# Reuse of shared SBUF scratch between the query and key bf16 splits, in the software-pipelined attention and MoE kernel

A Trainium2 kernel in raw Bass, reviewed for correctness before it was run.

## The reference

~~~python
import numpy as np
import jax
import jax.numpy as jnp
def _softmax(x, axis=-1):
    return jax.nn.softmax(x, axis=axis)
def _gelu(x):
    return jax.nn.gelu(x, approximate=True)
def _silu(x):
    return jax.nn.silu(x)
def _sigmoid(x):
    return jax.nn.sigmoid(x)
def _layernorm(x, axis=-1, eps=1e-05):
    m = jnp.mean(x, axis=axis, keepdims=True)
    v = jnp.var(x, axis=axis, keepdims=True)
    return (x - m) / jnp.sqrt(v + eps)
def _scatter_add(tgt, idx, src, axis=0):
    return tgt.at[idx].add(src)
def _segment_sum(src, seg, n):
    return jax.ops.segment_sum(src, seg, n)
kernel_name = 'mk_seq_preln_d1_jaxref_r8_823598'
def setup_inputs(seed: int=0):
    np.random.seed(seed)
    _w = jnp.asarray
    def _L0_attn_setup():
        import jax, jax.numpy as jnp
        import numpy as np
        B, S, D = (2, 256, 128)
        N_HEADS, N_KV_HEADS = (16, 4)
        HEAD_DIM = D // N_HEADS
        KV_GROUPS = N_HEADS // N_KV_HEADS
        ROPE_BASE = 10000.0
        def _apply_rope(t, cos, sin):
            t1, t2 = jnp.split(t, 2, axis=-1)
            return jnp.concatenate([t1 * cos - t2 * sin, t1 * sin + t2 * cos], axis=-1)
        key = jax.random.key(seed)
        ks = jax.random.split(key, 5)
        s = 0.02
        return {'x': jax.random.normal(ks[0], (B, S, D), dtype=jnp.float32), 'wq': jax.random.normal(ks[1], (D, D), dtype=jnp.float32) * s, 'wk': jax.random.normal(ks[2], (D, N_KV_HEADS * HEAD_DIM), dtype=jnp.float32) * s, 'wv': jax.random.normal(ks[3], (D, N_KV_HEADS * HEAD_DIM), dtype=jnp.float32) * s, 'wo': jax.random.normal(ks[4], (D, D), dtype=jnp.float32) * s}
    _L0_attn_in = _L0_attn_setup()
    def _L0_ffn_setup():
        import jax, jax.numpy as jnp
        import numpy as np
        B, S, H, E, K, I = (1, 64, 128, 16, 4, 128)
        ALPHA, LIMIT = (1.702, 7.0)
        key = jax.random.key(seed)
        ks = jax.random.split(key, 7)
        return {'hidden_states': jax.random.normal(ks[0], (B, S, H), jnp.float32), 'router_w': jax.random.normal(ks[1], (H, E), jnp.float32) * 0.02, 'router_b': jax.random.normal(ks[2], (E,), jnp.float32) * 0.02, 'gate_up_proj': jax.random.normal(ks[3], (E, H, 2 * I), jnp.float32) * 0.02, 'gate_up_bias': jax.random.normal(ks[4], (E, 2 * I), jnp.float32) * 0.02, 'down_proj': jax.random.normal(ks[5], (E, I, H), jnp.float32) * 0.02, 'down_bias': jax.random.normal(ks[6], (E, H), jnp.float32) * 0.02}
    _L0_ffn_in = _L0_ffn_setup()
    _d = {'L0_attn_x': _L0_attn_in['x'], 'L0_attn_wq': _L0_attn_in['wq'], 'L0_attn_wk': _L0_attn_in['wk'], 'L0_attn_wv': _L0_attn_in['wv'], 'L0_attn_wo': _L0_attn_in['wo'], 'L0_ffn_router_w': _L0_ffn_in['router_w'], 'L0_ffn_router_b': _L0_ffn_in['router_b'], 'L0_ffn_gate_up_proj': _L0_ffn_in['gate_up_proj'], 'L0_ffn_gate_up_bias': _L0_ffn_in['gate_up_bias'], 'L0_ffn_down_proj': _L0_ffn_in['down_proj'], 'L0_ffn_down_bias': _L0_ffn_in['down_bias']}
    _x0 = _d['L0_attn_x']
    _d['L0_attn_x'] = jax.random.normal(jax.random.fold_in(jax.random.key(seed), 1), (8, 512, 128), dtype=_x0.dtype)
    del _x0
    return _d
def reference(L0_attn_x, L0_attn_wq, L0_attn_wk, L0_attn_wv, L0_attn_wo, L0_ffn_router_w, L0_ffn_router_b, L0_ffn_gate_up_proj, L0_ffn_gate_up_bias, L0_ffn_down_proj, L0_ffn_down_bias):
    def _L0_attn_ref(x, wq, wk, wv, wo):
        import jax, jax.numpy as jnp
        import numpy as np
        B, S, D = (2, 256, 128)
        N_HEADS, N_KV_HEADS = (16, 4)
        HEAD_DIM = D // N_HEADS
        KV_GROUPS = N_HEADS // N_KV_HEADS
        ROPE_BASE = 10000.0
        def _apply_rope(t, cos, sin):
            t1, t2 = jnp.split(t, 2, axis=-1)
            return jnp.concatenate([t1 * cos - t2 * sin, t1 * sin + t2 * cos], axis=-1)
        Bx, Sx, Dx = x.shape
        q = (x @ wq).reshape(Bx, Sx, N_HEADS, HEAD_DIM)
        k = (x @ wk).reshape(Bx, Sx, N_KV_HEADS, HEAD_DIM)
        v = (x @ wv).reshape(Bx, Sx, N_KV_HEADS, HEAD_DIM)
        half = HEAD_DIM // 2
        inv_freq = 1.0 / ROPE_BASE ** (jnp.arange(0, half, dtype=jnp.float32) / half)
        pos = jnp.arange(Sx, dtype=jnp.float32)
        ang = pos[:, None] * inv_freq[None, :]
        cos = jnp.cos(ang)[:, None, :]
        sin = jnp.sin(ang)[:, None, :]
        q = _apply_rope(q, cos, sin)
        k = _apply_rope(k, cos, sin)
        k = jnp.broadcast_to(k[:, :, None, :, :], (Bx, Sx, KV_GROUPS, N_KV_HEADS, HEAD_DIM)).reshape(Bx, Sx, N_HEADS, HEAD_DIM)
        v = jnp.broadcast_to(v[:, :, None, :, :], (Bx, Sx, KV_GROUPS, N_KV_HEADS, HEAD_DIM)).reshape(Bx, Sx, N_HEADS, HEAD_DIM)
        scale = 1.0 / jnp.sqrt(jnp.float32(HEAD_DIM))
        scores = jnp.einsum('bshd,bthd->bhst', q, k) * scale
        causal = jnp.tril(jnp.ones((Sx, Sx), dtype=bool))
        scores = jnp.where(causal[None, None, :, :], scores, jnp.float32(-jnp.inf))
        attn = jax.nn.softmax(scores, axis=-1)
        out = jnp.einsum('bhst,bthd->bshd', attn, v).reshape(Bx, Sx, Dx)
        return out @ wo
    def _L0_ffn_ref(hidden_states, router_w, router_b, gate_up_proj, gate_up_bias, down_proj, down_bias):
        import jax, jax.numpy as jnp
        import numpy as np
        B, S, H, E, K, I = (1, 64, 128, 16, 4, 128)
        ALPHA, LIMIT = (1.702, 7.0)
        b, s, h = hidden_states.shape
        x = hidden_states.reshape(-1, h)
        logits = x @ router_w + router_b
        topv, topi = jax.lax.top_k(logits, K)
        topw = jax.nn.softmax(topv, axis=-1)
        one_hot = (topi[..., None] == jnp.arange(E)).astype(topw.dtype)
        scores = jnp.einsum('tk,tke->te', topw, one_hot)
        gu = jnp.einsum('th,ehf->tef', x, gate_up_proj) + gate_up_bias
        gate = jnp.minimum(gu[..., ::2], LIMIT)
        up = jnp.clip(gu[..., 1::2], -LIMIT, LIMIT)
        glu = gate * jax.nn.sigmoid(gate * ALPHA)
        act = (up + 1.0) * glu
        expert_out = jnp.einsum('tei,eih->teh', act, down_proj) + down_bias
        out = jnp.einsum('te,teh->th', scores, expert_out)
        return out.reshape(b, s, h)
    x = L0_attn_x
    x = x + _L0_attn_ref(_layernorm(x, axis=-1), L0_attn_wq, L0_attn_wk, L0_attn_wv, L0_attn_wo)
    x = x + _L0_ffn_ref(_layernorm(x, axis=-1), L0_ffn_router_w, L0_ffn_router_b, L0_ffn_gate_up_proj, L0_ffn_gate_up_bias, L0_ffn_down_proj, L0_ffn_down_bias)
    return x
_drawn_inputs = setup_inputs
def setup_inputs(seed=0):
    import zlib
    import numpy as np
    out = dict(_drawn_inputs(seed))
    spreads = {}
    factors = {'L0_attn_wq': 8.0,
     'L0_attn_wk': 8.0,
     'L0_attn_wv': 8.0,
     'L0_attn_wo': 8.0,
     'L0_ffn_router_w': 3.801,
     'L0_ffn_router_b': 8.0,
     'L0_ffn_gate_up_proj': 4.154,
     'L0_ffn_gate_up_bias': 8.0,
     'L0_ffn_down_proj': 4.079,
     'L0_ffn_down_bias': 5.573}
    for name, (base, spread) in spreads.items():
        noise = np.random.default_rng([zlib.crc32(name.encode()), seed]).standard_normal(out[name].shape)
        drawn = base * np.exp(spread * noise) if base else spread * noise
        out[name] = jnp.asarray(drawn.astype(out[name].dtype))
    for name, factor in factors.items():
        out[name] = (out[name] * factor).astype(out[name].dtype)
    return out
~~~

## The kernel before

This version failed with a data race:

~~~text
RaceCondition: Single-core race (core 0)
WRITE(left) without proper synchronization with prior op READ(left) which is DVE instruction #31, but this WRITE is only synchronized with DVE instructions through #30.
Prior Instruction I-5586 : DVE TensorTensor wait:S[part_b]>=1 out=[dt.bfloat16@qparts_set+1024:[[1536, 128], [1, 512]]] in=[dt.float32@left_set:[[512, 128], [1, 512]], dt.bfloat16@qparts_set+512:[[1536, 128], [1, 512]]] op=AluOpType.subtract  update:S[part_c]++1
Current Instruction I-5588 : DVE TensorTensor wait:S[part_a]>=2 out=[dt.float32@left_set:[[512, 32], [1, 512]]] in=[dt.float32@rope_set:[[512, 32], [1, 512]], dt.bfloat16@kparts_set:[[1536, 32], [1, 512]]] op=AluOpType.subtract  update:S[part_r]++1
~~~

~~~python
from contextlib import ExitStack
import numpy as np
import concourse.bass as bass
from concourse import mybir
ALU = mybir.AluOpType
ACT = mybir.ActivationFunctionType
F32 = mybir.dt.float32
BF16 = mybir.dt.bfloat16
AX_X = mybir.AxisListType.X
P = 128
B, S, D = 8, 512, 128
NH, NKV, HD = 16, 4, 8
E, TOPK, FF = 16, 4, 128
NT = S // P
NG = NH // NKV
EPS = 1e-5
ALPHA, LIMIT = 1.702, 7.0
NEG = -1.0e30
BIG = 3.0e38
Q_PART = (0, 0, 0, 1, 1, 2)
K_PART = (0, 1, 2, 0, 1, 0)
NR = len(Q_PART)
STACK = NR * HD
NU = NG * NT * 2
NV = NG * NT
NM = NG * 11
RING = 8
LAG = 4
M_SLOT0 = 5
JOBS = (("v", "m"), ("oT0", "tail"), ("xT", "p"), ("oT1", "tail"), ("mB", "m_prev"), ("q", "p"), ("oT2", "tail"), ("qr", "p"),
        ("oT3", "tail"), ("k", "p"), ("onT", "tail"), ("kr", "p"), ("y", "tail"), ("x2", "tail"), ("mA", "m"), ("lg", "tail"),
        ("rT", "tail"), ("bias", "tail"))
def stages(n):
    return {"e": 1 <= n <= B, "e_prev": 2 <= n <= B + 1, "m": 0 <= n < B, "m_prev": 1 <= n <= B, "p": n < B - 1, "tail": n >= 2}
def jobs_of(n):
    return [name for name, stage in JOBS if stages(n)[stage]]
class Step:
    def __init__(self, t, par, like):
        self.t, self.par = t, par
        has = stages(like)
        self.e, self.e_prev, self.m, self.m_prev, self.p, self.tail = (has[k] for k in ("e", "e_prev", "m", "m_prev", "p", "tail"))
        self.jobs = jobs_of(like)
        before = sum(len(jobs_of(n)) for n in range(-1, min(like, 2)))
        self.before = before + len(JOBS) * (t - 2) if 2 <= like <= B - 2 else before + sum(len(jobs_of(n)) for n in range(2, like))
    def filled(self, job):
        return self.before + self.jobs.index(job) + 1
    def free(self, job):
        return self.before + self.jobs.index(job)
def m_slot(m):
    return M_SLOT0 + m * NU // NM
def v_slot(n):
    return 2 * n + LAG
def m_unit(m):
    g, k = divmod(m, 11)
    if k == 0:
        return 0, NG * g, 4
    if k < 3:
        return 1, NG * g + 2 * (k - 1), 2
    return (2, NG * g + k - 3, 1) if k < 7 else (3, NG * g + k - 7, 1)
def m_units_of(st, u):
    before = [(m, st.t - 1, 1 - st.par) for m in range(NM) if m_slot(m) == u + NU and st.m_prev]
    return before + [(m, st.t, st.par) for m in range(NM) if m_slot(m) == u and st.m]
def values_of(st, u):
    before = [(n, st.t - 2, st.par) for n in range(NV) if v_slot(n) == u + NU and st.e_prev]
    return before + [(n, st.t - 1, 1 - st.par) for n in range(NV) if v_slot(n) == u and st.e]
def build(nc, x, wq, wk, wv, wo, router_w, router_b, gate_up, gate_up_b, down, down_b, cos_q, sin_q, cos_k, sin_k, out):
    with ExitStack() as ctx:
        def sb(name, shape, dt=F32):
            return ctx.enter_context(nc.sbuf_tensor(name, shape, dt))
        def sem(name):
            return ctx.enter_context(nc.semaphore(name))
        X = sb("X", [P, B * NT, D])
        x2T = sb("x2T", [P, B * S])
        route = sb("route", [P, B * NT, E])
        ident = sb("ident", [P, P])
        ident_bf = sb("ident_bf", [P, P], BF16)
        mask = sb("mask", [P, 4, P], BF16)
        wq_raw, wk_raw = sb("wq_raw", [P, NH * HD]), sb("wk_raw", [P, NKV * HD])
        wq_p, wq_r = sb("wq_p", [P, HD, NH]), sb("wq_r", [P, HD, NH])
        wk_p, wk_r = sb("wk_p", [P, HD, NKV]), sb("wk_r", [P, HD, NKV])
        wv_s, wo_s = sb("wv_s", [P, NKV * HD]), sb("wo_s", [P, D])
        rw_s, rb_s = sb("rw_s", [P, E]), sb("rb_s", [P, E])
        cosq_s, sinq_s = sb("cosq_s", [P, S]), sb("sinq_s", [P, S])
        cosk_s, sink_s = sb("cosk_s", [NKV * HD, S]), sb("sink_s", [NKV * HD, S])
        gu_s = sb("gu_s", [P, E, 2 * FF])
        dn_s = sb("dn_s", [P, E, D])
        dnb_s = sb("dnb_s", [E, D])
        gub_s = sb("gub_s", [P, E, 2])
        gate_b, up_b = sb("gate_b", [P, E]), sb("up_b", [P, E])
        mhalf, limit = sb("mhalf", [P, NT]), sb("limit", [P, 1])
        stats, mv, veps, rstd = sb("stats", [P, NT, 6]), sb("mv", [P, NT, 2]), sb("veps", [P, NT]), sb("rstd", [P, NT])
        xn, xT = sb("xn", [P, NT, D]), sb("xT", [P, S])
        rope_c, rope_s, rope, left = sb("rope_c", [P, S]), sb("rope_s", [P, S]), sb("rope", [P, S]), sb("left", [P, S])
        qparts = sb("qparts", [P, 3, S], BF16)
        kparts = sb("kparts", [NKV * HD, 3, S], BF16)
        Qs = [sb(f"Qs{i}", [P, NH, S], BF16) for i in range(2)]
        Ks = [sb(f"Ks{i}", [P, NKV, S], BF16) for i in range(2)]
        Km = [sb(f"Km{i}", [P, NKV, S], BF16) for i in range(2)]
        Vs = [sb(f"Vs{i}", [P, NT, NKV, 32]) for i in range(2)]
        probs = sb("probs", [P, RING, 2, S])
        negmax = sb("negmax", [P, NT, NH])
        mparts = [sb(f"mparts{i}", [NH // 2, 2, S], BF16) for i in range(2)]
        oT = [sb(f"oT{i}", [P, NG, S]) for i in range(2)]
        rden, on = sb("rden", [P, NT, NH]), sb("on", [P, NT, D])
        onT = sb("onT", [P, S])
        x1 = sb("x1", [P, NT, D])
        stats2, mv2, veps2, rstd2 = sb("stats2", [P, NT, 6]), sb("mv2", [P, NT, 2]), sb("veps2", [P, NT]), sb("rstd2", [P, NT])
        x2n, x2s = sb("x2n", [P, NT, D]), sb("x2s", [P, S])
        lg, top, first4, cut = sb("lg", [P, NT, 24]), sb("top", [P, NT, 8]), sb("first4", [P, NT, 8]), sb("cut", [P, NT, 24])
        ldiff, lexp, chosen, lsum, lrec = (sb(n, [P, NT, k]) for n, k in (("ldiff", E), ("lexp", E), ("chosen", E), ("lsum", 1), ("lrec", 1)))
        wsel, rt = sb("wsel", [P, NT, E]), sb("rt", [P, NT, E])
        rtT = left[0:E, :]
        ps_e = ctx.enter_context(nc.psum_tensor("ps_e", [P, 2, 2, S], F32))
        ps_m = ctx.enter_context(nc.psum_tensor("ps_m", [P, 2, S], F32))
        ps_o = ctx.enter_context(nc.psum_tensor("ps_o", [P, S], F32))
        ps_x = ctx.enter_context(nc.psum_tensor("ps_x", [P, S], F32))
        q_dram = nc.dram_tensor("q_dram", [2, NR, P, S], BF16, kind="Internal").ap()
        k_dram = nc.dram_tensor("k_dram", [2, NR, NKV * HD, S], BF16, kind="Internal").ap()
        x_first, x_rest, w_in, moe_in, const_rdy = sem("x_first"), sem("x_rest"), sem("w_in"), sem("moe_in"), sem("const_rdy")
        init, perm, zero_v, biases = sem("init"), sem("perm"), sem("zero_v"), sem("biases")
        zero_g = sem("zero_g")
        st_done, mv_done, ve_done, rs_done, xn_done = (sem(n) for n in ("st_done", "mv_done", "ve_done", "rs_done", "xn_done"))
        x_fill, x_read = sem("x_fill"), sem("x_read")
        rope_add = sem("rope_add")
        part_a, part_r, part_b, part_c = sem("part_a"), sem("part_r"), sem("part_b"), sem("part_c")
        q_spill, k_spill = sem("q_spill"), sem("k_spill")
        stack_in = sem("stack_in")
        mx_mm, mx_red = sem("mx_mm"), sem("mx_red")
        mh_done, ml_done, m_in = sem("mh_done"), sem("ml_done"), sem("m_in")
        sc_mm, exp_done, causal = sem("sc_mm"), sem("exp_done"), sem("causal")
        pv_mm, o_ev = sem("pv_mm"), sem("o_ev")
        rden_done = sem("rden_done")
        st2_done, mv2_done, ve2_done, rs2_done, x2n_done = (sem(n) for n in ("st2_done", "mv2_done", "ve2_done", "rs2_done", "x2n_done"))
        x2_kept, top_done, first_done, diff_done, lexp_done = (sem(n) for n in ("x2_kept", "top_done", "first_done", "diff_done", "lexp_done"))
        cut_done, chosen_done, wsel_done, lsum_done, lrec_done, rt_done, rt_kept = (
            sem(n) for n in ("cut_done", "chosen_done", "wsel_done", "lsum_done", "lrec_done", "rt_done", "rt_kept"))
        def wait(eng, s, value):
            if not isinstance(value, int) or value > 0:
                eng.wait_ge(s, value)
        def tiles(t):
            return bass.ds(t * NT, NT)
        def steps(eng, step):
            for t in (-1, 0, 1):
                step(Step(t, t % 2, t))
            with eng.Fori(2, 5, 2) as t:
                step(Step(t, 0, 2))
                step(Step(t + 1, 1, 3))
            for t in range(B - 2, B + 2):
                step(Step(t, t % 2, t))
        gate_mm, up_mm = sem("gate_mm"), sem("up_mm")
        relu_done, v_done, act_done, down_mm, acc_done = (sem(n) for n in ("relu_done", "v_done", "act_done", "down_mm", "acc_done"))
        glu_done, rc_done, out_done = sem("glu_done"), sem("rc_done"), sem("out_done")
        rc, acc = sb("rc", [P, NT, E]), x1
        def ps_gate(e):
            return ps_e[:, e % 2, 0, :]
        def ps_up(e):
            return ps_e[:, e % 2, 1, :]
        def ps_down(e):
            return ps_m[:, e % 2, :]
        def relu_s(e):
            return probs[:, e % 2, 0, :]
        def glu_s(e):
            return probs[:, e % 2, 1, :]
        def v_s(e):
            return probs[:, 2 + e % 2, 0, :]
        def act_s(e):
            return probs[:, 4 + e % 2, 0, :]
        def pe_experts(pe):
            mm = nc.tensor.matmul
            pe.sem_inc(down_mm, 2)
            pe.wait_ge(x2_kept, B)
            pe.wait_ge(exp_done, NU * B)
            def down(c, e):
                pe.wait_ge(act_done, E * c + e + 3)
                pe.wait_ge(acc_done, E * c + e + 1)
                for i in range(NT):
                    last = mm(ps_down(e)[:, D * i:D * (i + 1)], act_s(e)[:, P * i:P * (i + 1)], dn_s[:, e, :], start=True, stop=True)
                last.then_inc(down_mm, 1)
            with pe.Fori(0, B) as c:
                for e in range(E):
                    x2 = x2T[:, bass.ds(c * S, S)]
                    pe.wait_ge(relu_done, E * c + e + 1)
                    mm(ps_gate(e), gu_s[:, e, 0:2 * FF:2], x2, start=True, stop=True).then_inc(gate_mm, 1)
                    pe.wait_ge(v_done, E * c + e + 1)
                    mm(ps_up(e), gu_s[:, e, 1:2 * FF:2], x2, start=True, stop=True).then_inc(up_mm, 1)
                    if e:
                        down(c, e - 1)
                down(c, E - 1)
        def act_experts(act):
            act.sem_inc(relu_done, 2)
            act.wait_ge(biases, 2)
            act.wait_ge(const_rdy, 4)
            with act.Fori(0, B) as c:
                for e in range(E):
                    act.wait_ge(gate_mm, E * c + e + 1)
                    nc.scalar.activation(relu_s(e), ps_gate(e), ACT.Relu, bias=gate_b[:, e:e + 1], scale=-1.0).then_inc(relu_done, 1)
                    act.wait_ge(relu_done, E * c + e + 3)
                    act.wait_ge(act_done, E * c + e + 1)
                    nc.scalar.activation(glu_s(e), relu_s(e), ACT.Gelu_apprx_sigmoid, bias=limit[:], scale=-1.0).then_inc(glu_done, 1)
        def dve_experts(dve):
            v = nc.vector
            dve.sem_inc(v_done, 2)
            dve.sem_inc(act_done, 2)
            dve.sem_inc(acc_done, 2)
            dve.wait_ge(rt_kept, B)
            def accumulate(c, e):
                dve.wait_ge(down_mm, E * c + e + 3)
                dve.wait_ge(acc_done, E * c + e + 2)
                for i in range(NT):
                    here = X[:, bass.ds(c * NT + i, 1), :].rearrange("p a d -> p (a d)")
                    last = v.scalar_tensor_tensor(out=here if e == E - 1 else acc[:, i, :], in0=ps_down(e)[:, D * i:D * (i + 1)],
                                                  scalar=rc[:, i, e:e + 1], in1=here if e == 0 else acc[:, i, :],
                                                  op0=ALU.mult, op1=ALU.add)
                last.then_inc(acc_done, 1)
            with dve.Fori(0, B) as c:
                dve.wait_ge(acc_done, E * c + 2)
                v.tensor_copy(rc[:], route[:, tiles(c), :]).then_inc(rc_done, 1)
                dve.wait_ge(rc_done, c + 1)
                for e in range(E):
                    dve.wait_ge(up_mm, E * c + e + 1)
                    v.tensor_scalar(v_s(e), ps_up(e), up_b[:, e:e + 1], LIMIT + 1.0, ALU.add, ALU.min).then_inc(v_done, 1)
                    dve.wait_ge(glu_done, E * c + e + 1)
                    dve.wait_ge(v_done, E * c + e + 3)
                    dve.wait_ge(down_mm, E * c + e + 1)
                    v.scalar_tensor_tensor(out=act_s(e), in0=v_s(e), scalar=1.0 - LIMIT, in1=glu_s(e),
                                           op0=ALU.max, op1=ALU.mult).then_inc(act_done, 1)
                    if e:
                        accumulate(c, e - 1)
                accumulate(c, E - 1)
        block = ctx.enter_context(nc.Block())
        @block.sync
        def _(sp):
            sp.dma_start(X[:, 0:NT, :], x[0].rearrange("(i p) d -> p i d", p=P)).then_inc(x_first, 16)
            sp.dma_start(wq_raw[:], wq).then_inc(w_in, 16)
            sp.dma_start(wk_raw[:], wk).then_inc(w_in, 16)
            sp.dma_start(wv_s[:], wv).then_inc(w_in, 16)
            sp.dma_start(cosq_s[:], cos_q).then_inc(w_in, 16)
            sp.dma_start(sinq_s[:], sin_q).then_inc(w_in, 16)
            sp.dma_start(cosk_s[:], cos_k).then_inc(w_in, 16)
            sp.dma_start(sink_s[:], sin_k).then_inc(w_in, 16)
            sp.dma_start(wo_s[:], wo).then_inc(w_in, 16)
            sp.dma_start(X[:, NT:B * NT, :], x[1:B].rearrange("b (i p) d -> p (b i) d", p=P)).then_inc(x_rest, 16)
            sp.dma_start(rw_s[:], router_w).then_inc(moe_in, 16)
            sp.dma_start(rb_s[:], router_b.unsqueeze(0).to_broadcast([P, E])).then_inc(moe_in, 16)
            sp.dma_start(dnb_s[:], down_b).then_inc(moe_in, 16)
            sp.dma_start(gub_s[:], gate_up_b.rearrange("e (f two) -> f e two", two=2)).then_inc(moe_in, 16)
            sp.dma_start(gu_s[:], gate_up.rearrange("e h f -> h e f")).then_inc(moe_in, 16)
            sp.dma_start(dn_s[:], down.rearrange("e f h -> f e h")).then_inc(moe_in, 16)
            sp.wait_ge(zero_v, 6)
            sp.wait_ge(zero_g, 8)
            def load_max(batch, par, half):
                sp.wait_ge(ml_done, 2 * batch + half + 1)
                heads = slice(8 * half, 8 * half + 8)
                sp.dma_start(Qs[par][STACK:STACK + 1, heads, :], mparts[half][:, 0, :]).then_inc(m_in, 16)
                sp.dma_start(Qs[par][STACK + 1:STACK + 2, heads, :], mparts[half][:, 1, :]).then_inc(m_in, 16)
            def step(st):
                t, par, nxt = st.t, st.par, 1 - st.par
                if st.m_prev:
                    load_max(t - 1, 1 - par, 1)
                if st.p:
                    sp.wait_ge(part_c, 2 * (t + 1) + 1)
                    for r in range(NR):
                        sp.dma_start(q_dram[nxt, r], qparts[:, Q_PART[r], :]).then_inc(q_spill, 16)
                    sp.wait_ge(part_c, 2 * (t + 1) + 2)
                    for r in range(NR):
                        sp.dma_start(k_dram[nxt, r], kparts[:, K_PART[r], :]).then_inc(k_spill, 16)
                if st.m:
                    load_max(t, par, 0)
                if st.p:
                    wait(sp, mx_mm, NM * t)
                    sp.wait_ge(k_spill, 96 * (t + 2))
                    k_flat = k_dram[nxt].rearrange("r (d h) t -> (r d) h t", d=HD)
                    sp.dma_start(Km[nxt][0:STACK], k_flat).then_inc(stack_in, 16)
                    wait(sp, sc_mm, NU * t)
                    sp.wait_ge(q_spill, 96 * (t + 2))
                    q_flat = q_dram[nxt].rearrange("r (d h) t -> (r d) h t", d=HD)
                    sp.dma_start(Qs[nxt][0:STACK], q_flat).then_inc(stack_in, 16)
                    sp.dma_start(Ks[nxt][0:STACK], k_flat).then_inc(stack_in, 16)
            steps(sp, step)
            with sp.Fori(0, B) as c:
                sp.wait_ge(acc_done, E * c + E + 2)
                sp.dma_start(out[bass.ds(c, 1)].rearrange("a (i p) d -> p (a i) d", p=P), X[:, tiles(c), :]).then_inc(out_done, 16)
            sp.wait_ge(out_done, 16 * B)
        @block.gpsimd
        def _(pool):
            g = nc.gpsimd
            g.memset(mhalf[:], -0.5).then_inc(const_rdy, 1)
            g.memset(limit[:], LIMIT).then_inc(const_rdy, 1)
            g.memset(ident[:], 0.0).then_inc(init, 1)
            g.memset(mask[:], 0.0).then_inc(init, 1)
            pool.wait_ge(init, 2)
            g.affine_select(out=ident[:], in_=ident[:], compare_op=ALU.not_equal, fill=1.0, base=0,
                            pattern=[[-1, P]], channel_multiplier=1).then_inc(init, 1)
            g.affine_select(out=mask[:], in_=mask[:], compare_op=ALU.is_ge, fill=NEG, base=0,
                            pattern=[[0, 4], [-1, P]], channel_multiplier=1).then_inc(const_rdy, 1)
            pool.wait_ge(init, 3)
            g.tensor_copy(ident_bf[:], ident[:]).then_inc(const_rdy, 1)
            g.memset(Qs[1][:].bitcast(F32), 0.0).then_inc(zero_g, 1)
            g.memset(Km[1][:].bitcast(F32), 0.0).then_inc(zero_g, 1)
            g.memset(Ks[1][:].bitcast(F32), 0.0).then_inc(zero_g, 1)
            g.memset(Vs[1][:], 0.0).then_inc(zero_g, 1)
            g.memset(lg[:], BIG).then_inc(zero_g, 1)
            g.memset(first4[:], BIG).then_inc(zero_g, 1)
            pool.wait_ge(zero_g, 6)
            g.memset(Vs[1][:, :, :, HD:HD + 1], 1.0).then_inc(zero_g, 1)
            pool.wait_ge(zero_g, 7)
            g.memset(Ks[1][32:64], 1.0).then_inc(zero_g, 1)
            pool.wait_ge(zero_g, 8)
            def step(st):
                t = st.t
                for u in range(NU):
                    if st.e:
                        pool.wait_ge(exp_done, NU * (t - 1) + u + 1)
                        pool.nop(nofuse=True)
                        diag = probs[:, u % RING, :, 0:P]
                        g.affine_select(out=diag, in_=diag, compare_op=ALU.is_ge, fill=0.0, base=0,
                                        pattern=[[0, 2], [1, P]], channel_multiplier=-1).then_inc(causal, 1)
                    if st.p and u == 1:
                        pool.wait_ge(ve_done, t + 2)
                        g.tensor_tensor(rstd[:], veps[:], mhalf[:], ALU.pow).then_inc(rs_done, 1)
                    if st.p and u == 9:
                        pool.wait_ge(x_read, st.filled("qr"))
                        g.tensor_tensor(rope[:], rope_c[:], rope_s[:], ALU.add).then_inc(rope_add, 1)
                    if st.p and u == 14:
                        pool.wait_ge(x_read, st.filled("kr"))
                        pool.wait_ge(part_r, 2 * (t + 1) + 1)
                        g.tensor_tensor(rope[0:32], rope_c[0:32], rope_s[0:32], ALU.add).then_inc(rope_add, 1)
                    if st.tail and u == 16:
                        pool.wait_ge(ve2_done, t - 1)
                        g.tensor_tensor(rstd2[:], veps2[:], mhalf[:], ALU.pow).then_inc(rs2_done, 1)
                    if st.tail and u == 21:
                        pool.wait_ge(x_read, st.filled("x2"))
                        g.tensor_copy(x2T[:, bass.ds((t - 2) * S, S)], x2s[:]).then_inc(x2_kept, 1)
                    if st.tail and u == 28:
                        pool.wait_ge(rt_done, t - 1)
                        g.tensor_copy(route[:, tiles(t - 2), :], rt[:]).then_inc(rt_kept, 1)
            steps(pool, step)
        @block.tensor
        def _(pe):
            mm = nc.tensor.matmul
            pe.wait_ge(const_rdy, 4)
            pe.wait_ge(perm, 6)
            def turn(job, st, source, rows=P):
                pe.wait_ge(x_read, st.free(job))
                for i in range(NT):
                    last = nc.tensor.transpose(ps_x[0:rows, P * i:P * (i + 1)], source(i), ident[:])
                last.then_inc(x_fill, 1)
            def product(job, st, left_side, right_side, width):
                pe.wait_ge(x_read, st.free(job))
                for i in range(NT):
                    last = mm(ps_x[:, width * i:width * (i + 1)], left_side[:, P * i:P * (i + 1)], right_side[:], start=True, stop=True)
                last.then_inc(x_fill, 1)
            def project(job, st, rows, w):
                pe.wait_ge(x_read, st.free(job))
                mm(ps_x[0:rows], w[:], xT[:], start=True, stop=True).then_inc(x_fill, 1)
            def step(st):
                t, par = st.t, st.par
                if isinstance(t, int) and t == 1:
                    pe.wait_ge(moe_in, 16 * 6)
                for u in range(NU):
                    if st.e:
                        g, j, pair = u // 8, u // 2 % NT, u % 2
                        if u in (0, NU // 2):
                            pe.wait_ge(m_in, 64 * (t - 1) + (32 if u == 0 else 64))
                        wait(pe, exp_done, NU * (t - 1) + u - 1)
                        for k in range(2):
                            h = NG * g + 2 * pair + k
                            last = mm(ps_e[:, u % 2, k, 0:S - P * j], Ks[1 - par][:, h % NKV, P * j:P * (j + 1)],
                                      Qs[1 - par][:, h, P * j:S], start=True, stop=True)
                        last.then_inc(sc_mm, 1)
                    for n, batch, bpar in values_of(st, u):
                        g, j = n // NT, n % NT
                        if j == 0:
                            wait(pe, o_ev, NG * batch + g)
                        pe.wait_ge(causal, NU * batch + 2 * n + 2)
                        for k in range(4):
                            last = mm(ps_o[32 * k:32 * k + 32, P * j:S], Vs[bpar][:, j, k, :],
                                      probs[:, (2 * n + k // 2) % RING, k % 2, 0:S - P * j],
                                      start=(j == 0), stop=(j == NT - 1))
                        last.then_inc(pv_mm, 1)
                    if st.m and u == 0:
                        pe.wait_ge(x_read, st.free("v"))
                        for i in range(NT):
                            last = mm(ps_x[:, 32 * i:32 * i + 32], xT[:, P * i:P * (i + 1)], wv_s[:], start=True, stop=True)
                        last.then_inc(x_fill, 1)
                    if st.tail and u in (3, 5, 8, 10):
                        i = (3, 5, 8, 10).index(u)
                        pe.wait_ge(o_ev, NG * (t - 1))
                        turn(f"oT{i}", st, lambda g: oT[par][:, g, P * i:P * (i + 1)])
                    if st.p and u == 4:
                        pe.wait_ge(xn_done, t + 2)
                        turn("xT", st, lambda i: xn[:, i, :])
                    if st.m_prev and u == 6:
                        pe.wait_ge(mx_red, NM * t)
                        turn("mB", st, lambda i: negmax[:, i, 8:16], rows=8)
                    if st.p and u == 7:
                        pe.wait_ge(x_read, st.filled("xT"))
                        project("q", st, P, wq_p)
                    if st.p and u == 9:
                        project("qr", st, P, wq_r)
                    if st.p and u == 11:
                        project("k", st, 32, wk_p)
                    if st.tail and u == 12:
                        pe.wait_ge(x_read, st.filled("oT3"))
                        turn("onT", st, lambda i: on[:, i, :])
                    if st.p and u == 13:
                        project("kr", st, 32, wk_r)
                    if st.tail and u == 14:
                        pe.wait_ge(x_read, st.filled("onT"))
                        product("y", st, onT, wo_s, D)
                    if st.tail and u == 20:
                        pe.wait_ge(x2n_done, t - 1)
                        turn("x2", st, lambda i: x2n[:, i, :])
                    if st.m and u == 22:
                        pe.wait_ge(mx_red, NM * t + NM // 2)
                        turn("mA", st, lambda i: negmax[:, i, 0:8], rows=8)
                    if st.tail and u == 23:
                        pe.wait_ge(x_read, st.filled("x2"))
                        product("lg", st, x2s, rw_s, E)
                    if st.tail and u == 28:
                        pe.wait_ge(rt_done, t - 1)
                        turn("rT", st, lambda i: rt[:, i, :], rows=E)
                    if st.tail and u == 30:
                        pe.wait_ge(x_read, st.filled("rT"))
                        product("bias", st, rtT, dnb_s, D)
                    for m, batch, bpar in m_units_of(st, u):
                        i, h0, nh = m_unit(m)
                        w = P * (i + 1)
                        if m == 0:
                            pe.wait_ge(stack_in, 48 * (batch + 1))
                        wait(pe, mx_red, NM * batch + m - 1)
                        bank = ps_m[:, m % 2, 0:nh * w].rearrange("p (h k) -> p h k", h=nh)
                        mm(bank[:, :, P * i:w], ident_bf[:], mask[:, 0:nh, :], start=True, stop=False, skip_group_check=True)
                        for k in range(nh):
                            h = h0 + k
                            last = mm(bank[:, k, :], Qs[bpar][:, h, P * i:w], Km[bpar][:, h % NKV, 0:w],
                                      start=False, stop=True, skip_group_check=True)
                        last.then_inc(mx_mm, 1)
            steps(pe, step)
            pe_experts(pe)
        @block.scalar
        def _(act):
            a = nc.scalar
            def step(st):
                t, par = st.t, st.par
                for u in range(NU):
                    if st.e:
                        j = u // 2 % NT
                        wait(act, pv_mm, NV * (t - 1) + (u - RING) // 2 + 1)
                        act.wait_ge(sc_mm, NU * (t - 1) + u + 1)
                        a.activation(probs[:, u % RING, :, 0:S - P * j], ps_e[:, u % 2, :, 0:S - P * j],
                                     ACT.Exp).then_inc(exp_done, 1)
                    for n, batch, bpar in values_of(st, u):
                        if n % NT == NT - 1:
                            g = n // NT
                            act.wait_ge(pv_mm, NV * batch + n + 1)
                            a.activation(oT[bpar][:, g, :], ps_o[:], ACT.Copy).then_inc(o_ev, 1)
                    if st.m and u == 0:
                        if isinstance(t, int) and t == 0:
                            act.wait_ge(zero_v, 6)
                            act.wait_ge(zero_g, 8)
                        act.wait_ge(x_fill, st.filled("v"))
                        a.activation(Vs[par][:, :, :, 0:HD], ps_x[:, 0:NT * 32].rearrange("p (i k d) -> p i k d", i=NT, d=HD),
                                     ACT.Copy).then_inc(x_read, 1)
                    if st.p and u == 4:
                        act.wait_ge(x_fill, st.filled("xT"))
                        a.activation(xT[:], ps_x[:], ACT.Copy).then_inc(x_read, 1)
                    if st.p and u in (11, 16):
                        w, parts, n = (P, qparts, 1) if u == 11 else (32, kparts, 2)
                        wait(act, q_spill if u == 11 else k_spill, 96 * (t + 1))
                        act.wait_ge(rope_add, 2 * (t + 1) + n)
                        a.activation(parts[:, 0, :], rope[0:w], ACT.Copy).then_inc(part_a, 1)
                    if st.p and u in (13, 18):
                        w, parts, n = (P, qparts, 1) if u == 13 else (32, kparts, 2)
                        act.wait_ge(part_r, 2 * (t + 1) + n)
                        a.activation(parts[:, 1, :], left[0:w], ACT.Copy).then_inc(part_b, 1)
                    if st.tail and u == 12:
                        act.wait_ge(x_fill, st.filled("onT"))
                        a.activation(onT[:], ps_x[:], ACT.Copy).then_inc(x_read, 1)
                    if st.tail and u == 20:
                        act.wait_ge(x_fill, st.filled("x2"))
                        wait(act, x2_kept, t - 2)
                        a.activation(x2s[:], ps_x[:], ACT.Copy).then_inc(x_read, 1)
                    if st.tail and u == 25:
                        act.wait_ge(diff_done, t - 1)
                        a.activation(lexp[:], ldiff[:], ACT.Exp).then_inc(lexp_done, 1)
                    if st.tail and u == 28:
                        act.wait_ge(x_fill, st.filled("rT"))
                        a.activation(rtT[:], ps_x[0:E, :], ACT.Copy).then_inc(x_read, 1)
            steps(act, step)
            act_experts(act)
        @block.vector
        def _(dve):
            v = nc.vector
            v.memset(Qs[0][:].bitcast(F32), 0.0).then_inc(zero_v, 1)
            v.memset(Km[0][:].bitcast(F32), 0.0).then_inc(zero_v, 1)
            v.memset(Ks[0][:].bitcast(F32), 0.0).then_inc(zero_v, 1)
            v.memset(Vs[0][:], 0.0).then_inc(zero_v, 1)
            dve.wait_ge(zero_v, 4)
            v.memset(Ks[0][32:64], 1.0).then_inc(zero_v, 1)
            v.memset(Vs[0][:, :, :, HD:HD + 1], 1.0).then_inc(zero_v, 1)
            dve.wait_ge(w_in, 16 * 8)
            half = HD // 2
            for raw, plain, swapped, n in ((wq_raw, wq_p, wq_r, NH), (wk_raw, wk_p, wk_r, NKV)):
                cols = raw[:].rearrange("p (h d) -> p d h", d=HD)
                v.tensor_copy(plain[:], cols).then_inc(perm, 1)
                v.tensor_copy(swapped[:, 0:half, :], cols[:, half:HD, :]).then_inc(perm, 1)
                v.tensor_copy(swapped[:, half:HD, :], cols[:, 0:half, :]).then_inc(perm, 1)
            dve.wait_ge(x_first, 16)
            def step(st):
                t, par = st.t, st.par
                if isinstance(t, int) and t == 1:
                    dve.wait_ge(moe_in, 16 * 6)
                    v.tensor_scalar(gate_b[:], gub_s[:, :, 0], -1.0, LIMIT, ALU.mult, ALU.add).then_inc(biases, 1)
                    v.tensor_scalar(up_b[:], gub_s[:, :, 1], 1.0, None, ALU.add).then_inc(biases, 1)
                    dve.wait_ge(zero_g, 8)
                for u in range(NU):
                    if st.p and u == 0:
                        if isinstance(t, int) and t == 0:
                            dve.wait_ge(x_rest, 16)
                        for i in range(NT):
                            last = v.bn_stats(stats[:, i, :], X[:, bass.ds((t + 1) * NT + i, 1), :].rearrange("p a d -> p (a d)"))
                        last.then_inc(st_done, 1)
                        dve.wait_ge(st_done, t + 2)
                        dve.nop(nofuse=True)
                        for i in range(NT):
                            last = v.bn_aggr(mv[:, i, :], stats[:, i, :])
                        last.then_inc(mv_done, 1)
                        dve.wait_ge(mv_done, t + 2)
                        v.tensor_scalar(veps[:], mv[:, :, 1], EPS, None, ALU.add).then_inc(ve_done, 1)
                    if st.p and u == 3:
                        dve.wait_ge(rs_done, t + 2)
                        for i in range(NT):
                            src = X[:, bass.ds((t + 1) * NT + i, 1), :].rearrange("p a d -> p (a d)")
                            last = v.tensor_scalar(xn[:, i, :], src, mv[:, i, 0:1], rstd[:, i:i + 1], ALU.subtract, ALU.mult)
                        last.then_inc(xn_done, 1)
                    if st.tail and u in (3, 5, 8, 10):
                        i = (3, 5, 8, 10).index(u)
                        dve.wait_ge(x_fill, st.filled(f"oT{i}"))
                        heads = ps_x[:].rearrange("p (h w) -> p h w", w=32)
                        v.reciprocal(rden[:, i, :], heads[:, :, HD]).then_inc(rden_done, 1)
                        dve.wait_ge(rden_done, NT * (t - 2) + i + 1)
                        v.tensor_tensor(on[:, i, :].rearrange("p (h d) -> p h d", d=HD), heads[:, :, 0:HD],
                                        rden[:, i, :].unsqueeze(2).to_broadcast([P, NH, HD]), ALU.mult).then_inc(x_read, 1)
                    for job, slot, batch, half in (("mB", 6, t - 1, 1), ("mA", 22, t, 0)):
                        if u == slot and job in st.jobs:
                            dve.wait_ge(x_fill, st.filled(job))
                            wait(dve, m_in, 64 * batch + 32 * half)
                            v.tensor_copy(mparts[half][:, 0, :], ps_x[0:8, :]).then_inc(mh_done, 1)
                            dve.wait_ge(mh_done, 2 * batch + half + 1)
                            v.tensor_tensor(mparts[half][:, 1, :], ps_x[0:8, :], mparts[half][:, 0, :], ALU.subtract).then_inc(ml_done, 1)
                            dve.wait_ge(ml_done, 2 * batch + half + 1)
                            dve.sem_inc(x_read, 1)
                    if st.p and u in (7, 9, 11, 13):
                        job, w, table, to = {7: ("q", P, cosq_s, rope_c), 9: ("qr", P, sinq_s, rope_s),
                                             11: ("k", 32, cosk_s, rope_c), 13: ("kr", 32, sink_s, rope_s)}[u]
                        if u == 11:
                            dve.wait_ge(rope_add, 2 * (t + 1) + 1)
                        dve.wait_ge(x_fill, st.filled(job))
                        v.tensor_tensor(to[0:w], ps_x[0:w], table[:], ALU.mult).then_inc(x_read, 1)
                    if st.p and u in (12, 17):
                        w, parts, n = (P, qparts, 1) if u == 12 else (32, kparts, 2)
                        dve.wait_ge(part_a, 2 * (t + 1) + n)
                        v.tensor_tensor(left[0:w], rope[0:w], parts[:, 0, :], ALU.subtract).then_inc(part_r, 1)
                    if st.p and u in (15, 19):
                        w, parts, n = (P, qparts, 1) if u == 15 else (32, kparts, 2)
                        dve.wait_ge(part_b, 2 * (t + 1) + n)
                        v.tensor_tensor(parts[:, 2, :], left[0:w], parts[:, 1, :], ALU.subtract).then_inc(part_c, 1)
                    if st.tail and u == 14:
                        dve.wait_ge(x_fill, st.filled("y"))
                        v.tensor_tensor(x1[:], X[:, tiles(t - 2), :], ps_x[:].rearrange("p (i d) -> p i d", d=D), ALU.add).then_inc(x_read, 1)
                    if st.tail and u == 15:
                        dve.wait_ge(x_read, st.filled("y"))
                        for i in range(NT):
                            last = v.bn_stats(stats2[:, i, :], x1[:, i, :])
                        last.then_inc(st2_done, 1)
                        dve.wait_ge(st2_done, t - 1)
                        dve.nop(nofuse=True)
                        for i in range(NT):
                            last = v.bn_aggr(mv2[:, i, :], stats2[:, i, :])
                        last.then_inc(mv2_done, 1)
                        dve.wait_ge(mv2_done, t - 1)
                        v.tensor_scalar(veps2[:], mv2[:, :, 1], EPS, None, ALU.add).then_inc(ve2_done, 1)
                    if st.tail and u == 18:
                        dve.wait_ge(rs2_done, t - 1)
                        for i in range(NT):
                            last = v.tensor_scalar(x2n[:, i, :], x1[:, i, :], mv2[:, i, 0:1], rstd2[:, i:i + 1], ALU.subtract, ALU.mult)
                        last.then_inc(x2n_done, 1)
                    if st.tail and u == 23:
                        dve.wait_ge(x_fill, st.filled("lg"))
                        v.tensor_tensor(lg[:, :, 0:E], ps_x[:, 0:NT * E].rearrange("p (i e) -> p i e", e=E),
                                        rb_s[:].unsqueeze(1).to_broadcast([P, NT, E]), ALU.add).then_inc(x_read, 1)
                    if st.tail and u == 24:
                        dve.wait_ge(x_read, st.filled("lg"))
                        dve.nop(nofuse=True)
                        for i in range(NT):
                            last = v.max(top[:, i, :], lg[:, i, 0:E])
                        last.then_inc(top_done, 1)
                        dve.wait_ge(top_done, t - 1)
                        v.tensor_tensor(ldiff[:], lg[:, :, 0:E], top[:, :, 0:1].to_broadcast([P, NT, E]), ALU.subtract).then_inc(diff_done, 1)
                        v.tensor_copy(first4[:, :, 0:TOPK], top[:, :, 0:TOPK]).then_inc(first_done, 1)
                    if st.tail and u == 25:
                        dve.wait_ge(first_done, t - 1)
                        dve.nop(nofuse=True)
                        for i in range(NT):
                            last = v.match_replace(cut[:, i, :], first4[:, i, :], lg[:, i, :], -BIG)
                        last.then_inc(cut_done, 1)
                        dve.wait_ge(cut_done, t - 1)
                        v.tensor_tensor(chosen[:], cut[:, :, 0:E], lg[:, :, 0:E], ALU.not_equal).then_inc(chosen_done, 1)
                    if st.tail and u == 26:
                        dve.wait_ge(chosen_done, t - 1)
                        dve.wait_ge(lexp_done, t - 1)
                        v.tensor_tensor(wsel[:], lexp[:], chosen[:], ALU.mult).then_inc(wsel_done, 1)
                        dve.wait_ge(wsel_done, t - 1)
                        v.tensor_reduce(lsum[:], wsel[:], AX_X, ALU.add).then_inc(lsum_done, 1)
                    if st.tail and u == 27:
                        dve.wait_ge(lsum_done, t - 1)
                        v.reciprocal(lrec[:], lsum[:]).then_inc(lrec_done, 1)
                        dve.wait_ge(lrec_done, t - 1)
                        wait(dve, rt_kept, t - 2)
                        v.tensor_tensor(rt[:], wsel[:], lrec[:].to_broadcast([P, NT, E]), ALU.mult).then_inc(rt_done, 1)
                    if st.tail and u == 30:
                        dve.wait_ge(x_fill, st.filled("bias"))
                        v.tensor_tensor(X[:, tiles(t - 2), :], x1[:], ps_x[:].rearrange("p (i d) -> p i d", d=D), ALU.add).then_inc(x_read, 1)
                    for m, batch, bpar in m_units_of(st, u):
                        i, h0, nh = m_unit(m)
                        w = P * (i + 1)
                        dve.wait_ge(mx_mm, NM * batch + m + 1)
                        v.tensor_reduce(negmax[:, i, h0:h0 + nh], ps_m[:, m % 2, 0:nh * w].rearrange("p (h k) -> p h k", h=nh),
                                        AX_X, ALU.max, negate=True).then_inc(mx_red, 1)
            steps(dve, step)
            dve_experts(dve)
def rope_tables(heads, scale):
    half = HD // 2
    freq = (np.float32(1.0) / np.float32(10000.0) ** (np.arange(half, dtype=np.float32) / np.float32(half))).astype(np.float32)
    ang = np.arange(S, dtype=np.float32)[:, None] * freq[None, :]
    cos = np.concatenate([np.cos(ang), np.cos(ang)], 1).T * np.float32(scale)
    sin = np.concatenate([-np.sin(ang), np.sin(ang)], 1).T * np.float32(scale)
    return tuple(np.ascontiguousarray(np.repeat(t, heads, 0), dtype=np.float32) for t in (cos, sin))
_INS = ["L0_attn_x", "L0_attn_wq", "L0_attn_wk", "L0_attn_wv", "L0_attn_wo", "L0_ffn_router_w", "L0_ffn_router_b",
        "L0_ffn_gate_up_proj", "L0_ffn_gate_up_bias", "L0_ffn_down_proj", "L0_ffn_down_bias"]
def kernel(**inputs):
    import concourse.bacc as bacc
    from concourse.bass_utils import run_bass_kernel_spmd
    nc = bacc.Bacc("TRN2", target_bir_lowering=False, num_devices=1)
    arrays = {f"in_{name}": np.ascontiguousarray(inputs[name]) for name in _INS}
    for name, table in zip(("cos_q", "sin_q", "cos_k", "sin_k"), rope_tables(NH, HD ** -0.5) + rope_tables(NKV, 1.0)):
        arrays[name] = table
    args = [nc.dram_tensor(name, a.shape, mybir.dt.from_np(a.dtype), kind="ExternalInput").ap() for name, a in arrays.items()]
    out = nc.dram_tensor("out", (B, S, D), F32, kind="ExternalOutput").ap()
    build(nc, *args, out)
    result = run_bass_kernel_spmd(nc, [arrays], core_ids=[0])
    return result.results[0]["out"]
~~~

## The change

The kernel pipelines eight batches through normalisation, RoPE, a three-way bf16 split of Q and K, attention and routing, with hand-written semaphores across all engines, and then runs the experts. The float32 scratch `left` holds the residual of the query split and afterwards that of the key split. The change makes VectorE wait on `part_c` before the key split overwrites `left`, so the query split's last subtraction has finished reading it. The wait is counted per step as `2 * (t + 1) + 1`, which matches two `part_c` increments per step.

~~~diff
--- before.py
+++ after.py
@@ -559,8 +559,10 @@
                         dve.wait_ge(x_fill, st.filled(job))
                         v.tensor_tensor(to[0:w], ps_x[0:w], table[:], ALU.mult).then_inc(x_read, 1)
                     if st.p and u in (12, 17):
                         w, parts, n = (P, qparts, 1) if u == 12 else (32, kparts, 2)
+                        if u == 17:
+                            dve.wait_ge(part_c, 2 * (t + 1) + 1)
                         dve.wait_ge(part_a, 2 * (t + 1) + n)
                         v.tensor_tensor(left[0:w], rope[0:w], parts[:, 0, :], ALU.subtract).then_inc(part_r, 1)
                     if st.p and u in (15, 19):
                         w, parts, n = (P, qparts, 1) if u == 15 else (32, kparts, 2)
~~~

## The check

The check is the build for the chip, then a run in the instruction-level simulator with its race detector on. The run must end, and the outputs must be finite and agree with the reference within bounds. The ways it can end:

A. it passes
B. a data race: two accesses to the same memory (SBUF, PSUM or DRAM) that nothing orders, a PSUM bank conflict among them
C. a semaphore race: a wait that different increments can meet, or an increment or clear that is not ordered with a wait and can change what the wait sees
D. deadlock or hang: instructions wait on each other for ever, whether the build finds the cycle, the simulator stops, or the run times out
E. NaN or inf turns up in an output or on the way
F. wrong values: finite, but they differ from the reference by more than the check allows
G. a read of memory that was never written or still holds another tile's data, or an access out of bounds
H. the build refuses the kernel: no space, an operand or instruction that the hardware rules do not allow, or a check of the builder such as low-precision accumulation
I. the chip stops the program with an error

## The review, before the run

**The changed line.** Query `part_c` at step t is increment 2(t+1)+1, issued by DVE at u=15. DVE waits for it at u=17, later in its own program order, so it cannot deadlock. It orders the reported pair. ACT's read of `left` at u=13 is already covered, because DVE waited on `part_b` at u=15.

**Other users of `left`.**
- `rtT = left[0:E, :]` is written by ACT at u=28 after `x_fill` of "rT". PE issued that fill after `rt_done`, which follows DVE's u=19 read. Safe.
- PE reads `rtT` for "bias", and DVE waits for that fill at u=30 before the next u=12 write. Safe.
- The u=19 read against the next u=12 write is closed by DVE's own `st_done` wait at u=0.

**ps_x.** PE's job order by u equals the order of `JOBS`. `before` is 0, 5, 12, then 20+18(t-2) for t=2 to 7. Every fill waits `x_read` at `free`. Safe.

**rope, qparts, kparts.** `rope_add`, `part_r`, the spill counts (96 per step) and, for the next step's write of `rope`, Pool's `x_read` wait at u=9 order the reuse. Safe.

**Qs, Ks, Km.** `stack_in` gains 48 per step and `m_in` 64 per batch. Reloads wait `mx_mm` at `NM * t` and `sc_mm` at `NU * t`. Half 1 of the max rows goes out only after PE has passed its u=0 wait. Safe.

**ps_m.** The mask matmul starts the bank and the head matmuls add or overwrite. This fits the zero-region rule in the Trainium skill page "PSUM — Partial Sum Buffer". Reuse waits `mx_red` two units back. Safe.

**probs.** With a ring of 8, exp u waits for the value unit of u-8. Safe.

**Vs.** This place deserves the least trust. There are two buffers, chosen by batch parity. NU=32, NV=16, and `v_slot(n)` is `2 * n + LAG` with `LAG = 4`. Units n=14 and n=15 therefore land in slots 32 and 34, which are u=0 and u=2 of the next step. `values_of` gives them as `(n, st.t - 2, st.par)`, so at step t they read `Vs[par]` for batch t-2.

In the same step the "v" job produces batch t, which has the same parity. PE at u=0 issues n=14 and then the V projection. ACT at u=0 waits only `x_fill >= st.filled("v")` and writes `Vs[par][:, :, :, 0:HD]`. PE reads `Vs[par][:, 3, k, :]` for n=15 two slots later.

At t=2 this is batch 0's last value unit (heads 12 to 15, key tile 3) against batch 2's V in `Vs[0]`.
- If ACT writes first, what PE knows of ACT comes from the u=2 score wait, `exp_done >= NU*(t-1)+1`. That is ACT's exp at u=0, which precedes the V copy. The `causal` wait is for the older batch, and j=3 takes no `o_ev` wait.
- If PE reads first, what ACT knows of PE reaches only the V matmuls at u=0.

Neither direction is ordered. ACT reaches the copy right after its u=0 exp, about when PE begins the u=2 scores, so the values would be wrong too. The race detector should stop the run before any comparison.

Steps -1, 0 and 1 never reach this pair, since `e_prev` starts at n=2. The earlier report came at step -1, so that run showed nothing about it.

**Initialisation.** Vs, Qs, Ks, Km, the tail of `lg` and `first4` are set before use through `zero_v` 6 and `zero_g` 8. Safe.

**Numerics.** The row max is subtracted through rows 48 and 49. Masked diagonal entries exceed zero only moderately before exp, so no overflow is expected.

**Build.** The change adds only a wait, and the earlier version already reached its race report.

Chances: A 7%, B 85%, C 2%, D 2%, E 0.5%, F 2%, G 0.5%, H 0.5%, I 0.5%.

Forecast: B.

## The result

The version failed with a data race.

~~~text
RaceCondition: Single-core race (core 0)
WRITE(Vs0) without proper synchronization with prior op READ(Vs0) which is PE instruction #387, but this WRITE is only synchronized with PE instructions through #378.
Prior Instruction I-1779 :  PE Matmult wait:S[causal]>=R[PE_tmp_1776] out=[dt.float32@ps_o_set+384:[[512, 32], [1, 128]]] in=[dt.float32@probs_set+6144:[[8192, 128], [1, 128]], dt.float32@Vs0_set+384:[[512, 128], [1, 32]]] start_tensor_calc=False stop_tensor_calc=True tile_size=(128, 32) tile_position=(0, 0) 
Current Instruction I-4560 : ACT Activation wait:S[x_fill]>=R[Activation_tmp_4557] out=[dt.float32@Vs0_set:[[512, 128], [32, 16], [1, 8]]] in=[dt.float32@ps_x_set:[[512, 128], [1, 128]], 0, 1, 0] func=ActivationFunctionType.Copy  update:S[x_read]++1
~~~

## The repair

A later version passed the same check. Against the failing version:

~~~diff
--- before.py
+++ after.py
@@ -378,7 +378,7 @@
                                       probs[:, (2 * n + k // 2) % RING, k % 2, 0:S - P * j],
                                       start=(j == 0), stop=(j == NT - 1))
                         last.then_inc(pv_mm, 1)
-                    if st.m and u == 0:
+                    if st.m and u == 2:
                         pe.wait_ge(x_read, st.free("v"))
                         for i in range(NT):
                             last = mm(ps_x[:, 32 * i:32 * i + 32], xT[:, P * i:P * (i + 1)], wv_s[:], start=True, stop=True)
@@ -455,10 +455,11 @@
                             g = n // NT
                             act.wait_ge(pv_mm, NV * batch + n + 1)
                             a.activation(oT[bpar][:, g, :], ps_o[:], ACT.Copy).then_inc(o_ev, 1)
-                    if st.m and u == 0:
+                    if st.m and u == 2:
                         if isinstance(t, int) and t == 0:
                             act.wait_ge(zero_v, 6)
                             act.wait_ge(zero_g, 8)
+                        wait(act, pv_mm, NV * (t - 1))
                         act.wait_ge(x_fill, st.filled("v"))
                         a.activation(Vs[par][:, :, :, 0:HD], ps_x[:, 0:NT * 32].rearrange("p (i k d) -> p i k d", i=NT, d=HD),
                                      ACT.Copy).then_inc(x_read, 1)
~~~

## Which parts matter

Each of these was run through the same check:

- only the part of the repair at lines 381 to 381 (from `if st.m and u == 0:`) of the failing version: passed the check
- only the part of the repair at lines 458 to 458 (from `if st.m and u == 0:`) of the failing version: passed the check
- only the part of the repair at lines 462 to 462 (from `act.wait_ge(x_fill, st.filled("v"))`) of the failing version: passed the check

## Why

**The fault.** `Vs` has two buffers chosen by batch parity, and the value units of one batch spill into the next step. `v_slot(n)` returns `2 * n + LAG` with `LAG = 4`, so n=14 and n=15 land in slots 32 and 34, which are u=0 and u=2 of the following step. `values_of` lists them as `(n, st.t - 2, st.par)`. In that same step the "v" job fills `Vs[par]` for batch t, which has the same parity as batch t-2.

On PE at u=0 the order is the scores, n=14, then the V projection, whose last matmul raises `x_fill`. On ACT at u=0 the copy into `Vs[par][:, :, :, 0:HD]` waits only for `act.wait_ge(x_fill, st.filled("v"))`. That covers n=14, which PE issues before the projection. It does not cover n=15, which PE issues two slots later.

**The numbers in the message.** The read is `Vs0_set+384`. A `Vs` row has 512 elements, 128 per key tile, so this is j=3, k=0. The operand `probs_set+6144` is ring slot 6, since each slot holds 1024 elements. Because 2·15 mod 8 = 6, this agrees with n=15.

Counting one PE instruction per matmul or transpose gives 8 in step -1, 112 in step 0 and 248 in step 1, or 368 in all. Step 2, the first loop trip, adds 2 scores, 4 for n=14 and 4 for the V projection. Its last V matmul is therefore #378, the "through #378" of the report.

After it come 2 for max unit 38, 2 scores at u=1, 2 for max unit 39 and 2 scores at u=2. The first matmul of n=15 is #387. The write is batch 2's V copy, and the read is batch 0's last value unit. The same pattern recurs wherever `st.m` and `st.e_prev` both hold, which is steps 2 to 7, on `Vs[0]` and `Vs[1]` in turn.

The `part_c` wait added in this version has nothing to do with it. The lines at fault were already there. The earlier race waited on `part_a` for 2, which is step -1 for the key split, so that run stopped before step 2.

**The repair.** Each of its three parts passed the check alone, so any one suffices for the check and together they are redundant.

- Line 381 moves the V projection on PE to u=2. Within a slot the value units precede the projection, so `x_fill` now comes after n=15 in PE order. ACT's existing wait then covers the read.
- Line 458 moves the copy on ACT to u=2. There ACT has already executed `act.wait_ge(pv_mm, NV * batch + n + 1)` for n=15 of batch t-2, because n=15 closes a group and that code comes first.
- Line 462 adds `wait(act, pv_mm, NV * (t - 1))`, which names the dependency directly: all 16 value units of every batch through t-2 are done. `wait` skips it at t=0 and t=1, where the value is not positive.

None of them closes a cycle. PE's n=15 needs ACT only as far as its u=0 exp (`exp_done` at `NU * (t - 1) + 1`), and ACT issues that before the copy in every variant. Each part puts a real order between the read and the write, so each is a cure and not a silencing. The `pv_mm` wait is the most robust as an order, since it names the last reads themselves; like the other two, it is free of deadlock because ACT's u=0 exp comes before the copy.

**Not settled.** The report names the read as the prior operation. It does not show whether any value in that run would have been wrong.

## On a chip

The fault could do harm on a chip: the Trainium skill's architecture overview says the engines run in parallel with only semaphores between them, and by the code no semaphore keeps ACT's copy behind PE's n=15 reads. If ACT got there first, heads 12 to 15 of queries 384 to 511 would take batch t's V for key tile 3 instead of batch t-2's, giving finite wrong values. Whether the timing would make this happen is not shown.

## The review in hindsight

The review named the fault and the letter. The deciding step was placing n=14 and n=15 in slots 32 and 34, noticing that `(n, st.t - 2, st.par)` meets the V copy of the same parity, and then asking what each engine knows of the other. "what ACT knows of PE reaches only the V matmuls at u=0" is what the report says with "through #378". It also found the right first trip, t=2, and explained why the earlier run, stopped at step -1, could not have shown this.

One real flaw is the claim "so the values would be wrong too". It rests on an estimate that ACT copies about when PE begins the u=2 scores, with no latencies worked out. The report lists the PE read as the prior operation, so the run does not support it. Missing order was enough for the forecast. The review gave PE's order, n=14 and then the V projection, but did not spell out that this order makes n=14 safe and leaves n=15 as the exposed unit, the one the message names.

## What to carry to other kernels

When a software pipeline lets the tail of one batch run in a later step, list which double-buffer half that tail still reads and which job refills the same half in that step. Then check that the refill waits for the last tail read. Of the reading engine's own instructions, a wait on some other one covers at most that instruction and what that engine issued before it, so a read placed two slots later stays uncovered. A race that stops the run early says nothing about steps it never reached, so a fix for one report needs a fresh look at the steady-state steps.
